# A change to a kernel

A Trainium2 kernel in raw Bass. Each change is traced through the code before it is run; then its result is given, and at the end why.

## The inputs

From the reference program:

~~~python
kernel_name = 'mk_gnn_resnorm_d4_gnn_r32_ae50f5'
~~~

The reference program's inputs, by name, type and shape:

~~~text
x: float32 [3125, 128]
src: int32 [100000]
dst: int32 [100000]
edge_type_500: int32 [100000]
L0_gnn_rel_emb: float32 [500, 128]
L0_gnn_W_neighbor: float32 [128, 128]
L0_gnn_loop_weight: float32 [128, 128]
L1_gnn_query_kernel: float32 [128, 128]
L1_gnn_query_bias: float32 [128]
L1_gnn_key_kernel: float32 [128, 128]
L1_gnn_key_bias: float32 [128]
L1_gnn_kernel: float32 [128, 128]
L1_gnn_bias: float32 [128]
L2_gnn_weight: float32 [128, 128]
L3_gnn_W1: float32 [128, 128]
L3_gnn_b1: float32 [128]
L3_gnn_W2: float32 [128, 128]
L3_gnn_b2: float32 [128]
~~~

## The kernel

This version passes the check below. Parts that the changes do not touch are left out, as marked.

~~~python
import concourse.bass as bass
from concourse import mybir
from contextlib import ExitStack
F32, BF16, F16, I32 = mybir.dt.float32, mybir.dt.bfloat16, mybir.dt.float16, mybir.dt.int32
ALU = mybir.AluOpType
ACT = mybir.ActivationFunctionType
AX = mybir.AxisListType
ds = bass.ds
N = 3125
E = 100000
D = 128
P = 128
NREL = 500
SB = -(-N // P)
TB = -(-NREL // P)
CW = 448
NC = -(-N // CW)
NP = NC * CW
EPS = 1e-5
RB = 112
RPC = CW // RB
NRB = NP // RB
W = 12
ND = SB * P
TG = 112
NG = 7
# ... lines 27 to 29 left out
T = 4
# ... lines 31 to 33 left out
WG = 32
# ... lines 35 to 44 left out
    def __init__(self, eng, sem, base=0):
        self.eng, self.sem, self.base, self.n = eng, sem, base, 0
# ... lines 47 to 62 left out
def allocate(nc, ctx):
# ... lines 64 to 68 left out
    m.passed = ctx.enter_context(nc.semaphore("passed"))
# ... lines 70 to 73 left out
def edge_tables(nc, m, src, dst, typ, base_d, ends_d, t):
    with ExitStack() as ctx:
        sb = lambda name, shape, dt: ctx.enter_context(nc.sbuf_tensor(name, shape, dt))
        flat = m.at[:, :, :].rearrange("p b d -> p (b d)")[0:TG, :].bitcast(F32)
        size, at = NG * P, [0]
        def carve(k, dt):
            at[0] += k * size
            return flat[:, at[0] - k * size:at[0]].bitcast(dt).rearrange("p (k g e) -> p k g e", k=k, e=P)
# ... lines 82 to 93 left out
        top = sb("top", [QP, QJ], F32)
# ... lines 95 to 100 left out
        loaded = ctx.enter_context(nc.semaphore("edges_loaded"))
        based = ctx.enter_context(nc.semaphore("bases_stored"))
        baseb = ctx.enter_context(nc.semaphore("bases_back"))
        ready = ctx.enter_context(nc.semaphore("tables_ready"))
        mnready = ctx.enter_context(nc.semaphore("mins_ready"))
        idr = ctx.enter_context(nc.semaphore("ident_ready"))
        turned = ctx.enter_context(nc.semaphore("tables_turned"))
        freed = ctx.enter_context(nc.semaphore("banks_freed"))
        dstep = ctx.enter_context(nc.semaphore("dve_step"))
        judged = ctx.enter_context(nc.semaphore("order_judged"))
        zeroed = ctx.enter_context(nc.semaphore("pool_step"))
# ... lines 112 to 115 left out
        def _(sp):
            for k, a in enumerate((dst, src, typ)):
# ... lines 118 to 123 left out
                if k == 0:
                    last = a[E - 1:E].rearrange("(p q e) -> p q e", p=1, q=1)
                    with nc.allow_non_contiguous_dma(reason="the last node fills up the last tiles"):
                        sp.dma_start(raw[r:r + 1, k, NG - 1, TR:P].unsqueeze(2), last.to_broadcast([1, P - TR, 1]),
                                     allow_slow_non_contiguous=True).then_inc(loaded, 16)
                        sp.dma_start(raw[r + 1:TG, k, NG - 1, :].unsqueeze(2), last.to_broadcast([TG - r - 1, P, 1]),
# ... lines 130 to 223 left out
        def _(pe):
# ... lines 225 to 227 left out
            for j in range(14):
# ... lines 229 to 231 left out
                for g in range(4 if h == 0 else 3):
                    last = nc.tensor.transpose(m.bank[j % 6][:, g * TG:(g + 1) * TG], fl[:, k, 4 * h + g, :],
                                               m.ident[0:TG, 0:TG])
                last.then_inc(turned, 1)
            pe.wait_ge(judged, 1)
            nc.tensor.transpose(m.bank[7][0:1, 0:QP], worst[:, 0:1], m.ident[0:QP, 0:QP]).then_inc(turned, 1)
def count_edges(nc, m, t):
    with ExitStack() as ctx:
        sb = lambda name, shape, dt: ctx.enter_context(nc.sbuf_tensor(name, shape, dt))
        hot = [sb(f"hot{h}", [P, HOT], BF16) for h in range(NH - 1)] + [t.spare]
# ... lines 242 to 244 left out
        names = "cleared col_ready mm_done evac bank_free any_keys any_hot any_used any_copied".split()
        cleared, col_ready, mm_done, evac, bank_free, any_keys, any_hot, any_used, any_copied = \
            (ctx.enter_context(nc.semaphore(n)) for n in names)
# ... lines 248 to 254 left out
        def _(v):
# ... lines 256 to 258 left out
            def one_hots(r, h):
                keys = lambda k, n: t.key[k][:, ds(T * r, T)].unsqueeze(1).unsqueeze(1).to_broadcast([P, n, W, T])
                iota = lambda n: t.iota[:, 0:W * n, :].rearrange("p (b d) u -> p b d u", d=W)
                row = t.rows[:, :, ds(T * r, T)].unsqueeze(2).to_broadcast([P, 2, P, T])
                v.tensor_tensor(hot_src[h][:, :, 0:W, :], iota(SB), keys(0, SB), op=ALU.is_equal)
                v.tensor_tensor(hot_typ[h][:, :, 0:W, :], iota(TB), keys(1, TB), op=ALU.is_equal)
# ... lines 265 to 307 left out
            with v.Else():
# ... lines 309 to 311 left out
                with v.Fori(0, NW) as w:
# ... lines 313 to 327 left out
                    v.tensor_copy(m.at[:, :, ds(w * W, W)],
# ... lines 329 to 332 left out
        def _(pe):
            bad = pe.value_load(t.bad[0:1, 0:1], min_val=0, max_val=1)
            with pe.If(bad == 0):
# ... lines 336 to 340 left out
                def tile(r, u, h, g, s, z, off):
# ... lines 342 to 346 left out
                    at, n = (0, WG) if z == 0 else (off, W)
                    src, typ = hot_src[h][:, :, 0:n, u], hot_typ[h][:, :, 0:n, u]
                    nc.tensor.matmul(win[:, 0:SA, ds(at, n)], hot_row[h][:, 0, :, u], src[:, 0:SA, :],
                                     start=z == 0, stop=z == G - 1)
                    nc.tensor.matmul(win[:, SA:SB, ds(at, n)], hot_row[h][:, 0, :, u], src[:, SA:SB, :],
                                     start=z == 0, stop=False)
                    nc.tensor.matmul(win[:, SB:SB + TB, ds(at, n)], hot_row[h][:, 1, :, u], typ,
# ... lines 354 to 365 left out
            with pe.Else():
                with pe.Fori(0, NW) as w:
                    pe.wait_ge(any_copied, 1 + w)
                    def pair(i, first, final):
                        for h in range(2):
                            pe.wait_ge(any_hot, NU * w + 2 * i + h + 1)
                            for u in range(T):
# ... lines 373 to 375 left out
                                last = nc.tensor.matmul(m.bank[1][:, 0:W * TB], hot_row[h][:, 1, :, u],
                                                        hot_typ[h][:, :, 0:W, u], start=start, stop=stop)
                            last.then_inc(any_used, 1)
# ... lines 379 to 407 left out
def column_sums(nc, m, t, rel, aggr_d, deg_d):
    with ExitStack() as ctx:
# ... lines 410 to 414 left out
        row, tail = t.far[0:1, 0:CW], t.far[0:1, CW:CW + ND - NP]
        sem = lambda name: ctx.enter_context(nc.semaphore(name))
        loaded, step, summed = (sem(f"rel_{n}") for n in "loaded step summed".split())
        copied, stored = sem("rel_copied"), [sem(f"rel_stored{h}") for h in range(2)]
        filled, counted, rowed, row_stored, turned, clipped = \
            (sem(f"deg_{n}") for n in "filled counted rowed row_stored turned clipped".split())
# ... lines 421 to 423 left out
        def _(sp):
# ... lines 425 to 429 left out
            sp.dma_start(deg[:, NP:ND], tail[:, :]).then_inc(turned, 16)
# ... lines 431 to 435 left out
            with nc.allow_non_contiguous_dma(reason="one short vector"):
                sp.dma_start(m.in_norm[:, :], deg_d[0:NP].rearrange("(b p) -> p b", p=RB)).then_inc(turned, 16)
# ... lines 438 to 444 left out
        def _(pe):
            pe.wait_ge(filled, 1)
            for c in range(NC):
                if c >= 2:
                    pe.wait_ge(rowed, c - 1)
                for b in range(SB):
                    last = nc.tensor.matmul(m.bank[2 + c % 2][0:1, 0:CW], ones[:, 0:1],
                                            m.at[:, b, c * CW:(c + 1) * CW], start=b == 0, stop=b == SB - 1)
                last.then_inc(counted, 1)
            pe.wait_ge(step, 4)
            for c in range(NC):
                if c >= 2:
                    pe.wait_ge(copied, c - 1)
                for k in range(3):
                    for b in range(TB):
                        last = nc.tensor.matmul(m.bank[c % 2][:, 0:CW], parts[k][:, b, :],
                                                t.rt[:, b, c * CW:(c + 1) * CW],
                                                start=k + b == 0, stop=k == 2 and b == TB - 1)
                last.then_inc(summed, 1)
# ... lines 464 to 489 left out
def layer_norm(v, s, m, y, o, st, mv, sd, normed, rooted, c):
# ... lines 491 to 494 left out
    for j in range(RPC):
        last = v.bn_aggr(mv[:, j, :], st[:, j, :])
    last.then_inc(normed, 1)
    v.wait_ge(rooted, 2 * c + 2)
    for j in range(RPC):
        last = v.tensor_scalar(o[:, j, :], y[:, j, :], mv[:, j, 0:1], sd[:, j:j + 1],
                               op0=ALU.subtract, op1=ALU.mult)
    return last
# ... lines 503 to 507 left out
def store_rows(sp, out, o, c, stored):
    if out.shape[0] >= NP or not isinstance(c, int) or c < NC - 1:
# ... lines 510 to 512 left out
    at = c * CW + full * RB
    sp.dma_start(out[c * CW:at, :].rearrange("(j p) f -> p j f", p=RB), o[:, 0:full, :]).then_inc(stored, 16)
    sp.dma_start(out[at:N, :], o[0:N - at, full, :]).then_inc(stored, 16)
# ... lines 516 to 518 left out
def graph_conv(nc, m, tag, x, scale, weight, post, out, residual=None, bias=None, loop_weight=None, aggr_d=None,
               relu=False, norm=True, loops=0, out_degree=False):
    with ExitStack() as ctx:
        sb = lambda name, shape, dt: ctx.enter_context(nc.sbuf_tensor(f"{tag}_{name}", shape, dt))
        xs = [sb(f"xs{i}", [P, SG, D], F32) for i in range(2)]
        parts = m.spare[:, 0:3 * SB * D].rearrange("p (k b f) -> p k b f", k=3, f=D)
        if out_degree:
            junk = sb("junk", [P, NP], BF16)
# ... lines 527 to 538 left out
        sem = lambda name, used=True: ctx.enter_context(nc.semaphore(f"{tag}_{name}")) if used else None
        w_loaded, rows_loaded, rows_used, summed, aggt_ready, mixed, step, finished, stored, out_free = \
            (sem(name) for name in "w_loaded rows_loaded rows_used summed aggt_ready mixed step finished stored "
             "out_free".split())
# ... lines 543 to 579 left out
        def _(pe):
# ... lines 581 to 583 left out
            def chunk(c, first):
                for b in range(SB):
                    if first and b % SG == 0:
                        pe.wait_ge(step, (b // SG + 1) * split_steps)
                    for k in range(3):
                        last = nc.tensor.matmul(bank_agg[:, 0:CW], parts[:, k, b, :], m.at[:, b, ds(c * CW, CW)],
                                                start=k + b == 0, stop=k == 2 and b == SB - 1)
                last.then_inc(summed, 1)
                if first:
                    pe.wait_ge(w_loaded, 16 * nw)
                if loop_weight is not None:
                    pe.wait_ge(rows_loaded, 16 * nl * (c + 1))
                    for j in range(RPC):
                        last = nc.tensor.transpose(bank_t[:, j * RB:(j + 1) * RB], xr[:, j, :], m.ident[0:RB, 0:RB])
                    last.then_inc(turned, 1)
# ... lines 599 to 605 left out
                for j in range(RPC):
                    last = nc.tensor.matmul(bank_rows[0:RB, j * D:(j + 1) * D], aggt[:, j * RB:(j + 1) * RB],
                                            w[:, :], start=True, stop=True)
                last.then_inc(mixed, 1)
# ... lines 610 to 613 left out
        def _(act):
            def count(b, before):
                act.wait_ge(counted, before + 1)
                nc.scalar.activation(junk[:, :], m.at[:, ds(b, 1), 0:NP].rearrange("p a n -> p (a n)"), ACT.Copy,
                                     accum_out=m.out_norm[:, ds(b, 1)]).then_inc(counted, 1)
            def body(c):
# ... lines 620 to 627 left out
                if out_degree and not isinstance(c, int):
# ... lines 629 to 643 left out
        def _(v):
            v.sem_inc(finished, 1)
            v.sem_inc(rows_used, 1)
            flat = [RB, RPC, D]
            if loops:
                for b in range(SB):
                    a = m.at[:, b, b * P:(b + 1) * P]
# ... lines 651 to 662 left out
            def body(c, s):
# ... lines 664 to 670 left out
                s.link(v.tensor_tensor(y[:, :, :], rows, post[:, ds(c * RPC, RPC)].unsqueeze(2).to_broadcast(flat),
                                       op=ALU.mult))
                if bias is not None:
                    s.link(v.tensor_tensor(y[:, :, :], y[:, :, :], bb[:, :].unsqueeze(1).to_broadcast(flat),
# ... lines 675 to 697 left out
HEADS = 8
HD = D // HEADS
NX = 6
KS = NX * HD
KM = KS + 3
Q_PIECES = (0, 1, 0, 1, 2, 0)
K_PIECES = (0, 0, 1, 1, 0, 2)
VW = 32
DG = 5
NDG = SB // DG
NS = 3
PARTS = ((0, 1536), (1536, NP))
NE = 8
LAG = 3
def turn_and_project(nc, m, ad, deg_d, x1, wq, bq, wk, bk, wv, qs, ks, vd):
    with ExitStack() as ctx:
# ... lines 714 to 720 left out
        vals = sb("vals", [RB, RPC, HEADS, VW], F32)
        onesb = sb("onesb", [P, (KM - KS) * HEADS * ND // P], BF16)
        zeros = sb("zeros", [P, HEADS, ND - NP], BF16)
        zerov = sb("zerov", [ND - NP, HEADS * VW], F32)
        TPC = 4
        rows = [m.spare[:, i * ND:(i + 1) * ND] for i in range(TPC)]
        sem = lambda name: ctx.enter_context(nc.semaphore("prj_" + name))
        (w_loaded, rows_loaded, x_turned, xt_ready, made, relued, step, split, valued, stored, filled,
         padded, out_free, turned, looped, clipped, degrees_loaded) = \
            (sem(n) for n in ("w_loaded rows_loaded x_turned xt_ready made relued step split valued stored "
                              "filled padded out_free turned looped clipped degrees_loaded").split())
# ... lines 732 to 744 left out
        def _(sp):
# ... lines 746 to 753 left out
            with nc.allow_non_contiguous_dma(reason="one short vector"):
                sp.dma_start(m.loop_norm[:, :], deg_d[0:NP].rearrange("(b p) -> p b", p=RB))\
# ... lines 756 to 758 left out
            sp.dma_start(ks[KS:KM, :, :].rearrange("r h n -> (r h n)").rearrange("(p f) -> p f", p=P), onesb[:, :])\
              .then_inc(padded, 16)
            for a in (qs, ks):
                sp.dma_start(a[0:KS, :, NP:ND], zeros[0:KS, :, :]).then_inc(padded, 16)
            sp.dma_start(vd[NP:ND, :], zerov[:, :]).then_inc(padded, 16)
            def store_turned(c, t):
# ... lines 765 to 767 left out
                sp.dma_start(ad[ds(i * P, P), :], rows[t][:, 0:NP]).then_inc(turned_stored[t // 2], 16)
            def body(c):
                if not isinstance(c, int):
# ... lines 771 to 773 left out
                hold(sp, split, 1 + 2 * (c + 1), m.passed)
                for k, (pcs, a) in enumerate(((Q_PIECES, qs), (K_PIECES, ks))):
# ... lines 776 to 778 left out
                if not isinstance(c, int):
# ... lines 780 to 783 left out
                if not isinstance(c, int):
# ... lines 785 to 790 left out
                if not isinstance(c, int):
# ... lines 792 to 797 left out
        def _(pe):
            pe.sem_inc(made, 1)
            pe.wait_ge(looped, SB)
            def turn(c, t):
                i = TPC * c + t
                for g, (lo, hi) in enumerate(groups):
                    pe.wait_ge(evac[g % 2], 2 * i + 1 + g // 2)
                    for b in range(lo, hi):
                        bank = m.bank[4 + 2 * (g % 2) + (b - lo) // 4]
                        last = nc.tensor.matmul(bank[:, (b - lo) % 4 * P:((b - lo) % 4 + 1) * P],
                                                m.at[:, b, ds(i * P, P)], m.identb[:, :], start=True, stop=True)
                    last.then_inc(turned, 1)
            def body(c):
                pe.wait_ge(rows_loaded, 16 * (c + 1))
                pe.wait_ge(xt_ready, c + 1)
                for j in range(RPC):
                    last = nc.tensor.transpose(bank_x[:, j * RB:(j + 1) * RB], xr[:, j, :], m.ident[0:RB, 0:RB])
                last.then_inc(x_turned, 1)
# ... lines 816 to 821 left out
                if not isinstance(c, int):
                    turn(c, 1)
                pe.wait_ge(valued, 1 + c)
                for j in range(RPC):
                    last = nc.tensor.matmul(bank_v[0:RB, j * D:(j + 1) * D], xt[:, j * RB:(j + 1) * RB],
                                            w[:, 2, :], start=True, stop=True)
                last.then_inc(made, 1)
                if not isinstance(c, int):
# ... lines 830 to 833 left out
        def copy_groups(wait, copy, engine, c, t, done):
            i = TPC * c + t
            wait(rows_free[t // 2], c + 1)
            for g in (engine, engine + 2):
                lo, hi = groups[g]
                first = 4 + 2 * (g % 2)
                wait(turned, 4 * i + g + 1)
                if hi - lo == 8:
                    copy(rows[t][:, lo * P:hi * P].rearrange("p (k n) -> p k n", n=512),
                         m.ps[:, first:first + 2, :]).then_inc(done, 1)
                else:
                    copy(rows[t][:, lo * P:hi * P], m.ps[:, first, 0:(hi - lo) * P]).then_inc(done, 1)
        @block.scalar
        def _(act):
            act.sem_inc(relued, 1)
            act.sem_inc(evac[0], 1)
            act.sem_inc(xt_ready, 1)
            act.wait_ge(w_loaded, 80)
            def copy_out(c, t):
                copy_groups(act.wait_ge, lambda out, in_: nc.scalar.activation(out, in_, ACT.Copy), 0, c, t, evac[0])
            def body(c):
                act.wait_ge(x_turned, c + 1)
                act.wait_ge(made, 1 + 3 * c)
                nc.scalar.activation(xt[:, :], bank_x[:, 0:CW], ACT.Copy).then_inc(xt_ready, 1)
                copy_out(c, 0)
                act.wait_ge(split, 1 + 2 * c)
                for k in range(2):
                    act.wait_ge(made, 1 + 3 * c + k + 1)
                    nc.scalar.activation(qk[k][:, :], bank_qk[k][:, 0:CW], ACT.Relu, bias=b2[:, k:k + 1])\
                      .then_inc(relued, 1)
                if not isinstance(c, int):
                    for t in range(1, TPC):
                        copy_out(c, t)
            over_chunks(act, body)
        @block.gpsimd
        def _(pool):
            pool.wait_ge(clipped, 3)
            for norm in (m.out_norm, m.loop_norm, m.loop_norm_s):
                pool.tensor_tensor(norm[:, :], norm[:, :], m.minus_half[0:norm.shape[0], 0:norm.shape[1]], op=ALU.pow)
        @block.vector
        def _(v):
            v.sem_inc(valued, 1)
            v.sem_inc(split, 1)
            v.sem_inc(evac[1], 1)
            for b in range(SB):
                a = m.at[:, b, b * P:(b + 1) * P]
                v.tensor_tensor(a, a, m.identb[:, :], op=ALU.add).then_inc(looped, 1)
            v.tensor_single_scalar(m.out_norm[:, :], m.out_norm[:, :], 1.0, op=ALU.max).then_inc(clipped, 1)
            v.memset(zeros[:, :, :], 0.0)
            v.memset(zerov[:, :], 0.0)
            v.memset(onesb[:, :], 1.0).then_inc(filled, 1)
            v.memset(vals[:, :, :, HD + 1:VW], 0.0)
            v.memset(vals[:, :, :, HD:HD + 1], 1.0).then_inc(filled, 1)
            v.wait_ge(filled, 2)
            def copy_out(c, t):
                copy_groups(v.wait_ge, v.tensor_copy, 1, c, t, evac[1])
            def body(c):
                s = Steps(v, step, 6 * c)
                copy_out(c, 0)
                v.wait_ge(out_free, c + 1)
                for k in range(2):
                    v.wait_ge(relued, 1 + 2 * c + k + 1)
                    s.link(v.tensor_copy(pieces[k][:, 0, :], qk[k][:, :]))
                    s.link(v.tensor_tensor(qk[k][:, :], qk[k][:, :], pieces[k][:, 0, :], op=ALU.subtract))
                    s.link(v.tensor_copy(pieces[k][:, 1, :], qk[k][:, :]))
                    v.tensor_tensor(pieces[k][:, 2, :], qk[k][:, :], pieces[k][:, 1, :], op=ALU.subtract)\
                     .then_inc(split, 1)
                if not isinstance(c, int):
                    copy_out(c, 1)
                v.wait_ge(made, 1 + 3 * c + 3)
                v.tensor_copy(vals[:, :, :, 0:HD],
                              bank_v[0:RB, :].rearrange("p (j h f) -> p j h f", j=RPC, h=HEADS))\
                 .then_inc(valued, 1)
                if not isinstance(c, int):
                    copy_out(c, 2)
                    copy_out(c, 3)
            over_chunks(v, body)
            v.wait_ge(degrees_loaded, 32)
            v.tensor_single_scalar(m.loop_norm[:, :], m.loop_norm[:, :], 1.0, op=ALU.add).then_inc(clipped, 1)
            v.tensor_single_scalar(m.loop_norm_s[:, :], m.loop_norm_s[:, :], 1.0, op=ALU.add).then_inc(clipped, 1)
# ... lines 914 to 967 stand in the diff
                        scores(2 * i + 2, at % 2, (at + 2) // 2 + 1 + i)
            @block.scalar
            def _(act):
                def make(b, r):
# ... lines 972 to 978 stand in the diff
                        for z in (1, 2):
                            nc.scalar.activation(mask[(at + z) % 2][:, :], make(2 * i + z, at + 2 * i + z),
                                                 ACT.Sign).then_inc(masked, 1)
            @block.vector
            def _(v):
                v.sem_inc(q_used, 1)
                v.memset(mx[0][:, :, :], 0.0).then_inc(maxed, NPT)
                v.wait_ge(maxed, NPT)
                def head(r, h, slot):
                    for part, (lo, hi) in enumerate(PARTS):
                        hold(v, scored, per * r + NPT * h + part + 1, m.passed)
                        v.tensor_tensor_reduce(
                            out=flat[:, lo:hi], in0=flat[:, lo:hi], in1=mask[slot][:, lo:hi],
                            scale=1.0, scalar=0.0, op0=ALU.mult, op1=ALU.max,
                            accum_out=mx[slot][:, h, part:part + 1]).then_inc(maxed, 1)
                def finish(b, r, hh, slot):
# ... lines 995 to 1001 stand in the diff
                        head(r, 0, slot)
                        if before is not None:
                            finish(before, r - 1, hh, 1 - slot)
                        for h in range(1, HH):
                            head(r, h, slot)
                    body(0, at, at % 2, None)
                    with v.Fori(0, SB // 2) as i:
                        body(2 * i + 1, at + 2 * i + 1, (at + 1) % 2, 2 * i)
                        body(2 * i + 2, at + 2 * i + 2, at % 2, 2 * i + 1)
                    finish(SB - 1, at + SB - 1, hh, at % 2)
        with ExitStack() as c2:
            sb2 = lambda name, shape, dt: c2.enter_context(nc.sbuf_tensor("neg_" + name, shape, dt))
            pcs = sb2("pieces", [P, SB, 3, HEADS], BF16)
            rows = sb2("rows", [3 * HEADS, ND], BF16)
            step = c2.enter_context(nc.semaphore("neg_step"))
            turned = c2.enter_context(nc.semaphore("neg_turned"))
            rowed = c2.enter_context(nc.semaphore("neg_rowed"))
            stored = c2.enter_context(nc.semaphore("neg_stored"))
            block = c2.enter_context(nc.Block())
            @block.vector
            def _(v):
                s = Steps(v, step)
                s.link(v.tensor_single_scalar(mall[:, :, :], mall[:, :, :], -1.0, op=ALU.mult))
                split3(v, s, [pcs[:, :, k, :] for k in range(3)], mall[:, :, :])
                v.wait_ge(turned, 1)
                v.tensor_copy(rows[:, 0:6 * 512].rearrange("p (k n) -> p k n", n=512), m.ps[0:3 * HEADS, 0:6, :])
                v.tensor_copy(rows[:, 6 * 512:ND], m.ps[0:3 * HEADS, 6, 0:P]).then_inc(rowed, 1)
            @block.tensor
            def _(pe):
                pe.wait_ge(step, 5)
                for b in range(SB):
                    last = nc.tensor.matmul(m.bank[b // 4][0:3 * HEADS, (b % 4) * P:(b % 4 + 1) * P],
                                            pcs[:, b, :, :], m.identb[:, :], start=True, stop=True)
                last.then_inc(turned, 1)
            @block.sync
            def _(sp):
                sp.wait_ge(rowed, 1)
                for k in range(3):
                    sp.dma_start(qs[KS + k, :, :], rows[k * HEADS:(k + 1) * HEADS, :]).then_inc(stored, 16)
                sp.wait_ge(stored, 48)
def attend(nc, m, x1, qs, ks, vd, ad, bias, out):
    with ExitStack() as ctx:
        sb = lambda name, shape, dt: ctx.enter_context(nc.sbuf_tensor("att_" + name, shape, dt))
        k = [sb(f"k{i}", [KM, HEADS, P], BF16) for i in range(DG)]
        vv = [sb(f"v{i}", [P, HEADS, VW], F32) for i in range(DG)]
        a = [sb(f"a{i}", [P, CW], BF16) for i in range(DG)]
        NQ = NE // 2
        more = sb("e", [P, 4, CW], F32)
        quad = [m.spare[:, i * 8 * CW:(i + 1) * 8 * CW].bitcast(F32).rearrange("p (z n) -> p z n", z=4)
                for i in range(NQ - 1)] + [more[:, :, :]]
        e = [quad[i // 2][:, 2 * (i % 2):2 * (i % 2) + 2, :] for i in range(NE)]
        q = sb("q", [KM, HEADS, CW], BF16)
        bb = m.spare[0:RB, TB * ND - 2 * D:].bitcast(F32)
        acc_y = sb("acc", [P, 2 * CW], F32)
        acc = acc_y[:, :].rearrange("p (z n) -> p z n", z=2)
        y = acc_y[0:RB, 0:RPC * D].rearrange("p (j f) -> p j f", f=D)
        xr = sb("xr", [RB, RPC, D], F32)
        o = y
        rden = sb("rden", [RB, 2, RPC, HEADS // 2], F32)
        st = sb("st", [RB, RPC, 6], F32)
        mv = sb("mv", [RB, RPC, 2], F32)
        sd = sb("sd", [RB, RPC], F32)
        names = ("b_loaded x_loaded scored exped weighed summed acc_ready turned step "
                 "normed rooted finished stored out_free turned_used").split()
        sems = {n: ctx.enter_context(nc.semaphore("att_" + n)) for n in names}
        (b_loaded, x_loaded, scored, exped, weighed, summed, acc_ready, turned, step,
         normed, rooted, finished, stored, out_free, turned_used) = (sems[n] for n in names)
        q_loaded = [ctx.enter_context(nc.semaphore(f"att_q{i}")) for i in range(2)]
        slot_loaded = [ctx.enter_context(nc.semaphore(f"att_slot{i}")) for i in range(DG)]
        block = ctx.enter_context(nc.Block())
        HP = HEADS // 2
        PB = SB * HP
        S0 = DG * HP // 2
        @block.sync
        def _(sp):
            def load_queries(c, part):
                heads = slice(0, 2) if part == 0 else slice(2, HEADS)
                sp.dma_start(q[:, heads, :], qs[:, heads, ds(c * CW, CW)]).then_inc(q_loaded[part], 16)
            def load_slot(c, g, i):
                hold(sp, summed, HP // 2 * ((c * NDG + g) * DG + i + 1), m.passed)
                row = (g * DG + i) * P
                sp.dma_start(k[i][:, :, :], ks[:, :, ds(row, P)]).then_inc(slot_loaded[i], 16)
# ... lines 1084 to 1109 left out
            for c in range(NC - 1):
# ... lines 1111 to 1113 left out
                hold(sp, scored, PB * (c + 1) - (HP - 1), m.passed)
                load_queries(c + 1, 0)
                hold(sp, scored, PB * (c + 1), m.passed)
# ... lines 1117 to 1124 left out
        def _(pe):
            def scores(n, i, h):
                if n >= NS:
                    pe.wait_ge(exped, n - NS + 1)
                for z in range(2):
                    last = nc.tensor.matmul(m.bank[2 * (n % NS) + z][:, 0:CW], k[i][:, 2 * h + z, :],
                                            q[:, 2 * h + z, :], start=True, stop=True)
                last.then_inc(scored, 1)
            def sums(c, d, start, stop):
                pe.wait_ge(weighed, 2 * SB * c + d + 1)
                for z in range(4):
                    head = 4 * (d % 2) + z
                    last = nc.tensor.matmul(m.bank[2 * NS + d % 2][VW * z:VW * (z + 1), 0:CW],
                                            vv[d // 2 % DG][:, head, :], quad[(2 * SB * c + d) % NQ][:, z, :],
                                            start=start, stop=stop)
                last.then_inc(summed, 1)
            def turn_sums(c):
                pe.wait_ge(acc_ready, c + 1)
                for z in range(2):
                    for j in range(RPC):
                        last = nc.tensor.transpose(m.bank[2 * NS + z][0:RB, j * P:(j + 1) * P],
                                                   acc[:, z, j * RB:(j + 1) * RB], m.ident[:, :])
                last.then_inc(turned, 1)
# ... lines 1148 to 1172 left out
        def _(act):
            for n in range(NC * PB):
                if n >= NE:
                    act.wait_ge(summed, (n - NE) // 2 + 1 + S0)
                act.wait_ge(scored, n + 1)
# ... lines 1178 to 1180 left out
        def _(v):
# ... lines 1182 to 1200 left out
            def rows(c):
# ... lines 1202 to 1208 left out
                for z in range(2):
                    s.done(v.tensor_tensor(y[:, :, z * half:(z + 1) * half].rearrange("p j (h f) -> p j h f", f=HD),
                                           sums[z][:, :, :, 0:HD],
                                           rden[:, z, :, :].unsqueeze(3).to_broadcast([RB, RPC, HEADS // 2, HD]),
# ... lines 1213 to 1233 left out
def pad_input(nc, m, x, x_pad, states):
    with ExitStack() as ctx:
        zeros = ctx.enter_context(nc.sbuf_tensor("pad_zeros", [ND - N, D], F32))
        zeroed = ctx.enter_context(nc.semaphore("pad_zeroed"))
        stored = ctx.enter_context(nc.semaphore("pad_stored"))
# ... lines 1239 to 1243 left out
        def _(sp):
# ... lines 1245 to 1247 left out
            for a in states:
                sp.dma_start(a[NP:ND, :], zeros[0:ND - NP, :]).then_inc(stored, 16)
            sp.wait_ge(stored, 16 * (2 + len(states)))
def build_program(nc, x, src, dst, edge_type_500, L0_gnn_rel_emb, L0_gnn_W_neighbor, L0_gnn_loop_weight,
# ... lines 1252 to 1257 left out
    deg_d, aggr_d = dram("deg_d", [ND], F32), dram("aggr_d", [P, NP], F32)
    qs, ks = (dram(n, [KM, HEADS, ND], BF16) for n in ("queries", "keys"))
    vd, ad = dram("values", [ND, HEADS * VW], F32), dram("counts_turned", [ND, NP], BF16)
    with ExitStack() as ctx:
# ... lines 1262 to 1265 left out
        m.at, t_rt = m.counts[:, 0:SB, :], m.counts[:, SB:SB + TB, :]
        m.spare = t_rt.rearrange("p b d -> p (b d)")
        pad_input(nc, m, x, x0, (x1, x2, x3, x4))
        with ExitStack() as tctx:
# ... lines 1270 to 1278 left out
            t.spare = tb("spare", [P, HOT], BF16)
            t.far = t.spare[:, 0:4 * NT].bitcast(F32)
# ... lines 1281 to 1291 left out
        turn_and_project(nc, m, ad, deg_d, x1, L1_gnn_query_kernel, L1_gnn_query_bias, L1_gnn_key_kernel,
                         L1_gnn_key_bias, L1_gnn_kernel, qs, ks, vd)
        score_maxima(nc, m, qs, ks)
        attend(nc, m, x1, qs, ks, vd, ad, L1_gnn_bias, x2)
# ... lines 1296 to 1317 left out
~~~

## The check

Each version is built for the chip and then run in the instruction-level simulator with its race detector on. The run must end, and the outputs must be finite and agree with the reference within bounds. A version can fail by a data race, a semaphore race, a deadlock, NaN or inf, wrong values, a read of memory that it has not written, or a refusal by the build. The simulator fills memory that was never written with NaN and refuses most reads of bytes that still belong to an earlier tile. The race detector takes semaphore waits and drains, with what follows from them, as order. Queue order serves between TensorE's matmuls and transposes, except in the row-tile case below; on another engine it does not order a compute instruction's write after an earlier compute instruction's read, whatever the distance. It also counts as data races, when nothing orders them, two engines on one PSUM bank and 32-partition quadrant, reads included; two matmuls from different row tiles of one tiling mode into one bank and quadrant; and two Pool instructions in which different Q7 cores both read or both write the same 16 partitions, the cores being counted from each operand's start partition. A wait on an engine's compute instruction covers its earlier compute instructions. Most reads of SBUF or PSUM bytes last written under another tensor's name are refused, padding included.

## Change 1, to the kernel above

~~~diff
--- before.py
+++ after.py
@@ -914,54 +914,57 @@
 def score_maxima(nc, m, qs, ks):
     with ExitStack() as ctx:
         sb = lambda name, shape, dt: ctx.enter_context(nc.sbuf_tensor("max_" + name, shape, dt))
-        HH = HEADS // 2
+        HH = HEADS
         mall = sb("mall", [P, SB, HEADS], F32)
         with ExitStack() as c2:
             sb2 = lambda name, shape, dt: c2.enter_context(nc.sbuf_tensor("max_" + name, shape, dt))
-            kk = m.spare[0:KS, 0:HH * NP].rearrange("p (h n) -> p h n", h=HH)
+            more = sb2("keys", [KS, HH // 2, NP], BF16)
+            kk = [m.spare[0:KS, h * NP:(h + 1) * NP] for h in range(HH // 2)] + [more[:, h, :] for h in range(HH // 2)]
             q = [sb2(f"q{i}", [KS, HH, P], BF16) for i in range(2)]
-            mask = [sb2(f"mask{i}", [P, NP], BF16) for i in range(2)]
+            mask = [sb2(f"mask{i}", [P, NP], mybir.dt.uint8) for i in range(2)]
             flat = m.ps[:, :, :].rearrange("p k n -> p (k n)")
             mx = [sb2(f"mx{i}", [P, HH, len(PARTS)], F32) for i in range(2)]
-            names = "keys_loaded q_used scored maxed masked stepped".split()
+            names = "q_used scored maxed masked stepped".split()
             sems = {n: c2.enter_context(nc.semaphore("max_" + n)) for n in names}
-            keys_loaded, q_used, scored, maxed, masked, stepped = (sems[n] for n in names)
+            q_used, scored, maxed, masked, stepped = (sems[n] for n in names)
             block = c2.enter_context(nc.Block())
             q_loaded = [c2.enter_context(nc.semaphore(f"max_q_loaded{i}")) for i in range(2)]
+            head_loaded = [c2.enter_context(nc.semaphore(f"max_head_loaded{h}")) for h in range(3)]
             NPT = len(PARTS)
             per = NPT * HH
             @block.sync
             def _(sp):
-                for hh in range(2):
+                for hh in range(1):
                     at = hh * SB
-                    if hh:
-                        sp.wait_ge(q_used, SB + 1)
-                    sp.dma_start(kk[:, :, :], ks[0:KS, hh * HH:(hh + 1) * HH, 0:NP]).then_inc(keys_loaded, 16)
                     def load(b, slot, used):
                         if used is not None:
                             hold(sp, q_used, used + 1, m.passed)
                         sp.dma_start(q[slot][:, :, :], qs[0:KS, hh * HH:(hh + 1) * HH, ds(b * P, P)])\
                           .then_inc(q_loaded[slot], 16)
-                    load(0, at % 2, None if hh == 0 else at - 1)
+                    load(0, 0, None)
+                    for h in range(HH):
+                        sp.dma_start(kk[h], ks[0:KS, h, 0:NP]).then_inc(head_loaded[(h + 3) // 4], 16)
                     with sp.Fori(0, SB // 2) as i:
                         load(2 * i + 1, (at + 1) % 2, at + 2 * i)
                         load(2 * i + 2, at % 2, at + 2 * i + 1)
             @block.tensor
             def _(pe):
-                for hh in range(2):
+                for hh in range(1):
                     at = hh * SB
                     def scores(b, slot, uses):
                         r = at + b
                         pe.wait_ge(q_loaded[slot], 16 * uses)
                         for h in range(HH):
+                            if isinstance(b, int):
+                                if h in (0, 1, 5):
+                                    pe.wait_ge(head_loaded[(h + 3) // 4], (16, 64, 48)[(h + 3) // 4])
                             for part, (lo, hi) in enumerate(PARTS):
                                 pe.wait_ge(maxed, per * r + NPT * h + part + 1)
                                 for col in range(lo, hi, 512):
                                     n = min(512, hi - col)
-                                    last = nc.tensor.matmul(flat[:, col:col + n], q[slot][:, h, :], kk[:, h, col:col + n],
+                                    last = nc.tensor.matmul(flat[:, col:col + n], q[slot][:, h, :], kk[h][:, col:col + n],
                                                             start=True, stop=True)
                                 last.then_inc(scored, 1)
-                    pe.wait_ge(keys_loaded, 16 * (hh + 1))
                     scores(0, at % 2, at // 2 + 1)
                     with pe.Fori(0, SB // 2) as i:
                         scores(2 * i + 1, (at + 1) % 2, (at + 1) // 2 + 1 + i)
@@ -972,7 +975,7 @@
                     if not (isinstance(r, int) and r < 2):
                         act.wait_ge(q_used, r)
                     return m.at[:, ds(b, 1), 0:NP].rearrange("p a n -> p (a n)")
-                for hh in range(2):
+                for hh in range(1):
                     at = hh * SB
                     nc.scalar.activation(mask[at % 2][:, :], make(0, at), ACT.Sign).then_inc(masked, 1)
                     with act.Fori(0, SB // 2) as i:
@@ -995,7 +998,7 @@
                     v.wait_ge(maxed, per * (r + 1) + NPT)
                     v.tensor_reduce(mall[:, ds(b, 1), hh * HH:(hh + 1) * HH].rearrange("p a h -> p (a h)"),
                                     mx[slot][:, :, :], axis=AX.X, op=ALU.max).then_inc(q_used, 1)
-                for hh in range(2):
+                for hh in range(1):
                     at = hh * SB
                     def body(b, r, slot, before):
                         hold(v, masked, r + 1, m.passed)
~~~

### Trace

1. The diff by hunk.
 - `HH = HEADS // 2` becomes `HEADS`: 4 heads per pass become 8, in one pass.
 - `kk`: one view of `m.spare` becomes a list of 8, four slices of `m.spare` and four of a new tensor `more` [96, 4, NP] BF16.
 - `q`, `mx` double with HH. `mask` becomes uint8.
 - `keys_loaded` goes; `head_loaded[0..2]` arrives.
 - sync: one pass; the `q_used` wait before the second key load goes; eight key DMAs, one per head.
 - tensor: waits on `head_loaded` in the peeled tile, `kk[h][:, col:col + n]`.
 - scalar, vector: `range(2)` becomes `range(1)`.

2. Constants. N=3125, SB=25, NC=7, NP=3136, ND=3200, HEADS=8, HD=16, KS=96, NPT=2, per=16. PARTS are (0,1536) and (1536,3136): banks 0-2 and banks 3-6 (3072 to 3136 lies in bank 6). SB is odd, so tile 0 is peeled and 12 trips cover tiles 1 to 24.

3. Space. Is there room? `more` is 4*3136*2 = 25088 bytes per partition. `q` goes from 2*4*128*2 = 2048 to 4096 bytes; `mx` from 2*4*2*4 = 64 to 128; masks from 2*6272 = 12544 to 6272. Growth is 25088 + 2048 + 64 - 6272 = 20928 bytes. The persistent part: `m.counts` holds SB+TB = 29 blocks; `m.spare` has TB*ND = 12800 elements by attend's `TB * ND - 2 * D`, so a block is 3200 BF16 and the total 29*6400 = 185600 bytes. `mall` is 25*8*4 = 800. So the printed sum is 185600 + 800 + 25088 + 4096 + 6272 + 128 = 221984 bytes, before m.ident (512), m.identb (256), the norms and other members.

4. The limit. The Trainium skill's SBUF page gives 224 KiB active = 229376 bytes, and about 208 KiB = 212992 usable where the 16 KiB descriptor scratch is reserved. Does the sum of 221984 fit? It exceeds 212992 by about 9 KB but lies 7392 under 229376. Which limit governs here can be judged by another scope of the passing code. In attend: k is 5*8*128*2 = 10240; vv 5*8*32*4 = 5120; a 5*448*2 = 4480; `more` 4*448*4 = 7168; q 8*448*2 = 7168; acc 2*448*4 = 3584; xr 4*128*4 = 2048; rden 2*4*4*4 = 128; st 96; mv 32; sd 16. That sums to 40080.

5. With counts, 185600 + 40080 = 225680 bytes, which passes today, and that already exceeds 212992. So the scratch is not taken from this kernel, or is configured smaller; the limit in force is at least 225680 plus the m members. The new sum 221984 is 3696 below attend's. score_maxima's tensors are freed in their own ExitStack, and both functions are called at the same level of `build_program`. `mall` is counted. The neg scope gains nothing: pieces 25*3*8*2 = 1200 and rows 6400. Space closes by attend's larger total.

6. Views. `kk[h] = m.spare[0:KS, h*NP:(h+1)*NP]`, h up to 3: end 12544 of 12800, inside. `more[:, h, :]` is [96, 3136]. `kk[h][:, col:col+n]` is 2-D [96, n], n = 512 or 64; the stationary `q[slot][:, h, :]` is [96, 128]. Both start at partition 0. The DMA source `ks[0:KS, h, 0:NP]` is [96, 3136], matching `kk[h]`. Legal.

7. Names: `m.spare` is a view of `m.counts`, written by `kk[h]` DMAs and read under the same tensor. `more` is fully written by DMAs for heads 4 to 7 before use. Earlier users of m.spare (`rows` in turn_and_project) ended with their block, and the first old pass wrote the same bytes 0:HH*NP = 12544 elements with no further wait.

8. `head_loaded` indices: (h+3)//4 gives h=0 → 0; h=1..4 → 1; h=5..7 → 2. Counts: 16, 64, 48. The waits at h in (0,1,5) are for (16,64,48)[0,1,2]: each equals the full total of its semaphore. Could an intermediate value be met by mixed increments? No: every wait is for the sum of all DMAs on it, so each has landed. h=2,3,4 and 6,7 follow on PE in program order after the waits.

9. `isinstance(b, int)`: tile 0 is called as `scores(0, ...)`, an int; trips pass `2 * i + 1`, an expression. So waits run once. If `Fori` yielded ints, the waits would merely repeat with values already reached.

10. q loads. `load(0, 0, None)` then the keys, then the loop with used = 2i for slot 1 and 2i+1 for slot 0. Trip i=0: load(1, slot 1, used 0): `hold(q_used, 1)`; the vector start increments to 1, so it passes. load(2, slot 0, 1): q_used >= 2, which is the finish of tile 0. Finish r gives q_used = r+2, after waiting `maxed >= per*(r+1)+NPT`, so all reductions of tile r are done, hence its matmuls. Trip 11: load(24, slot 0, 23): q_used >= 24 is finish of tile 22, which used slot 0. Good. PE waits: tile 0 16*1; tile 1 slot 1 16*(0+1); tile 2 16*(2//2+0+... = (0+2)//2+1+i → 2). Tile 24: 16*13; slot 0 loads are tiles 0,2,..,24 = 13. Good. Loads to one slot are spaced by a `q_used` wait tied to the prior tile, so no shared-semaphore ambiguity.

11. Deadlock: the sync queue issues keys before q tile 1; it waits on nothing but `q_used` 1 there. PE tile 0 needs head_loaded and maxed; initial `maxed` is NPT = 2, and head 0 part 0 waits `maxed >= 1`, part 1 waits 2. Head 1 part 0 waits 3: first reduction of head 0. Head waits `scored >= 16r + 2h + part + 1`. Chain progresses. Is `maxed >= 1` for head 0 part 0 met by one increment of 2 only? The memset is the sole source then. Fine.

12. finish(before) is placed after head(r,0): its wait is `maxed >= 16*r + 2` for before = r-1, that is per*(r-1+1)+2: memset 2 plus 16r reductions. Met by earlier vector work; it covers tile r-1 wholly. mx slots alternate; slot reuse at tile r+2 follows finish r on the same engine, whose reduce reads `mx[slot]`. Is that WAR ordered for the vector? finish(r) runs in tile r+1 after head 0; tile r+2's head 0 writes mx[slot] after `hold(scored ...)`. PE's matmul of tile r+2 waits `maxed >= 16(r+2)+1`, met by vector instructions after finish r, and a wait on an engine's compute instruction covers its earlier compute instructions. Closed, with `scored` coming back. The q_used increment also fires there.

13. Mask: ACT Sign writes uint8: values 0 or 1 from edge counts, exact. `in1=mask[slot][:, lo:hi]` as uint8 beside fp32 PSUM `in0`: the Vector page says streams are converted, and only one input is in PSUM. uint8 at offset 1536 may start anywhere. ACT writing an integer dtype into SBUF: no PSUM write rule applies. Is Sign positive for diagonal and counts? Counts are non-negative, so no -1 arises.

14. Mask slots: `make` waits `q_used >= r` for r >= 2, finish of tile r-2; slot r%2 free. With `range(1)`, at=0: first mask int 0, then r = 2i+1 and 2i+2; r=1 as an expression waits q_used >= 1, met at start. `hold(v, masked, r+1)` holds.

15. finish writes `mall[:, ds(b,1), 0:8]`, rearranged to [128, 8], from mx [128, 8, 2] reduced over X: shape matches. Final `finish(24, 24, 0, 0)`: `at % 2` = 0, slot of tile 24. The block end orders `mall` before the neg block.

16. `hold` and `Fori` innards are unprinted; the call patterns keep their old form with `m.passed` and same counts style. Counts reach 25*16+2 = 402, the same as 2 passes of 25*8 + 2 before.

17. Weighing: the riskiest new accesses are the reads of `kk[h]` (closed by `head_loaded` full totals) and the space of `more` (closed by attend's larger total). The uint8 mask is the remaining uncertainty, for the build or the reduce; the printed rules allow it. The forecast is a pass.

Verdict before the run: it passes the check (chance of passing: 83 in 100).

### Result

The version passed the check. It also gave the right result on a Trainium2 chip.

## Why change 1 passed

A near version was refused by the build:

~~~text
AssertionError: ran out of SBUF while allocating tensor max_mask1 (dt.bfloat16[128, 3136]); need 6272B, have 3872B (base=225472, top=229344)
  line 1316, in kernel: build_program(nc, *args)
  line 1295, in build_program: score_maxima(nc, m, qs, ks)
  line 924, in score_maxima: mask = [sb2(f"mask{i}", [P, NP], BF16) for i in range(2)]
  line 920, in <lambda>: sb2 = lambda name, shape, dt: c2.enter_context(nc.sbuf_tensor("max_" + name, shape, dt))
~~~

From that version to this one:

~~~diff
--- before.py
+++ after.py
@@ -922,12 +922,13 @@
             kk = [m.spare[0:KS, h * NP:(h + 1) * NP] for h in range(HH // 2)] + [more[:, h, :] for h in range(HH // 2)]
             q = [sb2(f"q{i}", [KS, HH, P], BF16) for i in range(2)]
-            mask = [sb2(f"mask{i}", [P, NP], BF16) for i in range(2)]
+            mask = [sb2(f"mask{i}", [P, NP], mybir.dt.uint8) for i in range(2)]
             flat = m.ps[:, :, :].rearrange("p k n -> p (k n)")
             mx = [sb2(f"mx{i}", [P, HH, len(PARTS)], F32) for i in range(2)]
-            names = "keys_loaded q_used scored maxed masked stepped".split()
+            names = "q_used scored maxed masked stepped".split()
             sems = {n: c2.enter_context(nc.semaphore("max_" + n)) for n in names}
-            keys_loaded, q_used, scored, maxed, masked, stepped = (sems[n] for n in names)
+            q_used, scored, maxed, masked, stepped = (sems[n] for n in names)
             block = c2.enter_context(nc.Block())
             q_loaded = [c2.enter_context(nc.semaphore(f"max_q_loaded{i}")) for i in range(2)]
+            head_loaded = [c2.enter_context(nc.semaphore(f"max_head_loaded{h}")) for h in range(3)]
             NPT = len(PARTS)
             per = NPT * HH
@@ -943,5 +944,5 @@
                     load(0, 0, None)
                     for h in range(HH):
-                        sp.dma_start(kk[h], ks[0:KS, h, 0:NP]).then_inc(keys_loaded, 16)
+                        sp.dma_start(kk[h], ks[0:KS, h, 0:NP]).then_inc(head_loaded[(h + 3) // 4], 16)
                     with sp.Fori(0, SB // 2) as i:
                         load(2 * i + 1, (at + 1) % 2, at + 2 * i)
@@ -956,5 +957,6 @@
                         for h in range(HH):
                             if isinstance(b, int):
-                                pe.wait_ge(keys_loaded, 16 * (h + 1))
+                                if h in (0, 1, 5):
+                                    pe.wait_ge(head_loaded[(h + 3) // 4], (16, 64, 48)[(h + 3) // 4])
                             for part, (lo, hi) in enumerate(PARTS):
                                 pe.wait_ge(maxed, per * r + NPT * h + part + 1)
~~~

The place most likely to break was SBUF space. One pass over all eight heads adds `more = sb2("keys", [KS, HH // 2, NP], BF16)`, which is 25088 bytes per partition. The line that makes it fit is `mask = [sb2(f"mask{i}", [P, NP], mybir.dt.uint8) for i in range(2)]`.

The near version kept BF16 masks of 6272 bytes each. The message shows it refused at `max_mask1` with base 225472 and top 229344, so 3872 bytes were left and the buffer was 2400 short. With uint8, both masks take 6272 bytes together, so they also end at 225472. The two `mx` tensors bring that to 225600, leaving 3744. The limit comes from the message; the sizes come from the code.

The other risk was the key loads. The near version put eight DMAs on `keys_loaded` and waited for `16 * (h + 1)`. The Trainium skill's DMA page says that in-flight DMAs sharing a semaphore can fill each other's count. That fault was not run there, because the build stopped first. Here each `head_loaded` wait, `(16, 64, 48)`, equals the full total of one, four and three DMAs.

The trace in hindsight. The forecast was right. Steps 3 to 5 decided the space question and step 8 the key loads. 

Step 3's printed sum of 221984 omits 3616 bytes; the message implies a true end of 225600. Steps 4 and 5 rested on inference about the scratch carveout. The message settles it: with the top at 229344, the base of 225472 holds only 3616 bytes beside the printed sizes, less than a 16 KiB scratch, so the comparison with attend led to the right answer. Adding the same 3616 to attend's 225680 gives 229296, 48 below the top.

The result also settles step 13's and step 17's doubt about the uint8 mask, in the check and on the chip. Steps 3 and 16 depended on unprinted members, `hold` and `Fori`.

To carry over. When a change enlarges resident SBUF buffers, add up every tensor live in that scope against a scope known to fit, including any narrowed dtype that pays for the growth. When several DMAs in flight share a semaphore, check that each wait asks for the full total.
